# Moving the low half of the expert weight split from VectorE to GpSimd in the mixer's background work

A Trainium2 kernel in raw Bass, reviewed for correctness before it was run.

## The reference

~~~python
import numpy as np
import jax
import jax.numpy as jnp
def _softmax(x, axis=-1):
    return jax.nn.softmax(x, axis=axis)
def _gelu(x):
    return jax.nn.gelu(x, approximate=True)
def _silu(x):
    return jax.nn.silu(x)
def _sigmoid(x):
    return jax.nn.sigmoid(x)
def _layernorm(x, axis=-1, eps=1e-05):
    m = jnp.mean(x, axis=axis, keepdims=True)
    v = jnp.var(x, axis=axis, keepdims=True)
    return (x - m) / jnp.sqrt(v + eps)
def _scatter_add(tgt, idx, src, axis=0):
    return tgt.at[idx].add(src)
def _segment_sum(src, seg, n):
    return jax.ops.segment_sum(src, seg, n)
kernel_name = 'mk_xattn_ffn_d1_seqx_r4_145707'
def setup_inputs(seed: int=0):
    np.random.seed(seed)
    _w = jnp.asarray
    def _rec_inputs():
        import jax
        import jax.numpy as jnp
        _rk = jax.random.key(seed)
        x = -7.109e-05 + 0.9999 * jax.random.normal(jax.random.fold_in(_rk, 1), (4, 512, 512), jnp.float32)
        _lenS = 512 - jax.random.randint(jax.random.fold_in(_rk, 7), (4,), 0, max(1, 512 // 4) + 1, jnp.int32)
        _lenS2 = 512 - jax.random.randint(jax.random.fold_in(_rk, 8), (4,), 0, max(1, 512 // 4) + 1, jnp.int32)
        _ctx_2048P = jax.random.normal(jax.random.fold_in(_rk, 11), (4, 16, 512), jnp.float32)
        _ctx_2048c = jax.random.dirichlet(jax.random.fold_in(_rk, 511), 0.3 * jnp.ones((16,), jnp.float32), (4, 512))
        _ctx_2048t = jnp.einsum('bsk,bkd->bsd', _ctx_2048c, _ctx_2048P)
        _ctx_2048t = _ctx_2048t * jax.lax.rsqrt(jnp.mean(jnp.square(_ctx_2048t)) + 1e-12) * 0.953939
        ctx_2048 = -3.05549e-07 + 0.0199987 * (_ctx_2048t + 0.3 * jax.random.normal(jax.random.fold_in(_rk, 611), (4, 512, 512), jnp.float32))
        return (x, ctx_2048)
    x, ctx_2048 = _rec_inputs()
    def _L0_xattn_setup():
        import jax, jax.numpy as jnp
        import numpy as np
        FP8_MAX = 448.0
        ACT_EPS = 0.0001
        W_EPS = 1e-06
        BLK = 128
        def quant_dequant_act_1x128(x):
            E, M, K = x.shape
            xb = x.reshape(E, M, K // BLK, BLK)
            amax = jnp.max(jnp.abs(xb), axis=-1, keepdims=True)
            safe = jnp.maximum(amax, ACT_EPS)
            q = (xb * (FP8_MAX / safe)).astype(jnp.float8_e4m3fn)
            return (q.astype(jnp.float32) * (safe / FP8_MAX)).reshape(E, M, K)
        def quant_dequant_weight_128x128(w):
            E, N, K = w.shape
            wb = w.reshape(E, N // BLK, BLK, K // BLK, BLK)
            amax = jnp.max(jnp.abs(wb), axis=(2, 4), keepdims=True)
            safe = jnp.maximum(amax, W_EPS)
            q = (wb * (FP8_MAX / safe)).astype(jnp.float8_e4m3fn)
            return (q.astype(jnp.float32) * (safe / FP8_MAX)).reshape(E, N, K)
        key = jax.random.key(seed)
        kx, kw = jax.random.split(key)
        E, M, K, N = (8, 1024, 512, 512)
        x = jax.random.normal(kx, (E, M, K), dtype=jnp.float32)
        weight = jax.random.normal(kw, (E, N, K), dtype=jnp.float32) * 0.02
        return {'x': x, 'weight': weight}
    _L0_xattn_all = _L0_xattn_setup()
    _L0_xattn_in = {k: v for k, v in _L0_xattn_all.items() if k in ()}
    del _L0_xattn_all
    def _L0_ffn_setup():
        import jax, jax.numpy as jnp
        import numpy as np
        ROPE_THETA = 1000000.0
        TOP_K = 2
        def rmsnorm(x, w, eps=1e-06):
            xf = x.astype(jnp.float32)
            n = jax.lax.rsqrt(jnp.mean(xf * xf, axis=-1, keepdims=True) + eps)
            return (xf * n).astype(x.dtype) * w
        def rope_tables(seq_len, head_dim):
            freqs = 1.0 / ROPE_THETA ** (jnp.arange(0, head_dim, 2, dtype=jnp.float32) / head_dim)
            t = jnp.arange(seq_len, dtype=jnp.float32)
            f = jnp.outer(t, freqs)
            return (jnp.cos(f), jnp.sin(f))
        def apply_rope(x, cos, sin):
            half = x.shape[-1] // 2
            x1, x2 = (x[..., :half], x[..., half:])
            c = cos[None, None]
            s = sin[None, None]
            return jnp.concatenate([x1 * c - x2 * s, x2 * c + x1 * s], axis=-1)
        key = jax.random.key(seed)
        ks = jax.random.split(key, 8)
        B, S, D = (2, 512, 512)
        Hq, Hkv, hd = (16, 4, 128)
        E, I = (8, 352)
        sc = 0.02
        return {'hidden': jax.random.normal(ks[0], (B, S, D), jnp.float32), 'attn_norm_w': jnp.ones((D,), jnp.float32), 'q_w': jax.random.normal(ks[1], (Hq * hd, D), jnp.float32) * sc, 'k_w': jax.random.normal(ks[2], (Hkv * hd, D), jnp.float32) * sc, 'v_w': jax.random.normal(ks[3], (Hkv * hd, D), jnp.float32) * sc, 'o_w': jax.random.normal(ks[4], (D, Hq * hd), jnp.float32) * sc, 'q_norm_w': jnp.ones((hd,), jnp.float32), 'k_norm_w': jnp.ones((hd,), jnp.float32), 'ffn_norm_w': jnp.ones((D,), jnp.float32), 'gate_w': jax.random.normal(ks[5], (E, D), jnp.float32) * sc, 'wg': jax.random.normal(ks[6], (E, I, D), jnp.float32) * sc, 'wu': jax.random.normal(ks[7], (E, I, D), jnp.float32) * sc, 'wd': jax.random.normal(jax.random.fold_in(key, 99), (E, D, I), jnp.float32) * sc}
    _L0_ffn_all = _L0_ffn_setup()
    _L0_ffn_in = {k: v for k, v in _L0_ffn_all.items() if k in ('attn_norm_w', 'q_w', 'k_w', 'v_w', 'o_w', 'q_norm_w', 'k_norm_w', 'ffn_norm_w', 'gate_w', 'wg', 'wu', 'wd')}
    del _L0_ffn_all
    return {'x': x, 'ctx_2048': ctx_2048, 'L0_ffn_attn_norm_w': _L0_ffn_in['attn_norm_w'], 'L0_ffn_q_w': _L0_ffn_in['q_w'], 'L0_ffn_k_w': _L0_ffn_in['k_w'], 'L0_ffn_v_w': _L0_ffn_in['v_w'], 'L0_ffn_o_w': _L0_ffn_in['o_w'], 'L0_ffn_q_norm_w': _L0_ffn_in['q_norm_w'], 'L0_ffn_k_norm_w': _L0_ffn_in['k_norm_w'], 'L0_ffn_ffn_norm_w': _L0_ffn_in['ffn_norm_w'], 'L0_ffn_gate_w': _L0_ffn_in['gate_w'], 'L0_ffn_wg': _L0_ffn_in['wg'], 'L0_ffn_wu': _L0_ffn_in['wu'], 'L0_ffn_wd': _L0_ffn_in['wd']}
def reference(x, ctx_2048, L0_ffn_attn_norm_w, L0_ffn_q_w, L0_ffn_k_w, L0_ffn_v_w, L0_ffn_o_w, L0_ffn_q_norm_w, L0_ffn_k_norm_w, L0_ffn_ffn_norm_w, L0_ffn_gate_w, L0_ffn_wg, L0_ffn_wu, L0_ffn_wd):
    import jax
    import jax.numpy as jnp
    def _L0_xattn_ref(x, weight):
        import jax, jax.numpy as jnp
        import numpy as np
        FP8_MAX = 448.0
        ACT_EPS = 0.0001
        W_EPS = 1e-06
        BLK = 128
        def quant_dequant_act_1x128(x):
            E, M, K = x.shape
            xb = x.reshape(E, M, K // BLK, BLK)
            amax = jnp.max(jnp.abs(xb), axis=-1, keepdims=True)
            safe = jnp.maximum(amax, ACT_EPS)
            q = (xb * (FP8_MAX / safe)).astype(jnp.float8_e4m3fn)
            return (q.astype(jnp.float32) * (safe / FP8_MAX)).reshape(E, M, K)
        def quant_dequant_weight_128x128(w):
            E, N, K = w.shape
            wb = w.reshape(E, N // BLK, BLK, K // BLK, BLK)
            amax = jnp.max(jnp.abs(wb), axis=(2, 4), keepdims=True)
            safe = jnp.maximum(amax, W_EPS)
            q = (wb * (FP8_MAX / safe)).astype(jnp.float8_e4m3fn)
            return (q.astype(jnp.float32) * (safe / FP8_MAX)).reshape(E, N, K)
        xq = quant_dequant_act_1x128(x)
        wq = quant_dequant_weight_128x128(weight)
        return jnp.einsum('emk,enk->emn', xq, wq)
    def _L0_ffn_ref(hidden, attn_norm_w, q_w, k_w, v_w, o_w, q_norm_w, k_norm_w, ffn_norm_w, gate_w, wg, wu, wd):
        import jax, jax.numpy as jnp
        import numpy as np
        ROPE_THETA = 1000000.0
        TOP_K = 2
        def rmsnorm(x, w, eps=1e-06):
            xf = x.astype(jnp.float32)
            n = jax.lax.rsqrt(jnp.mean(xf * xf, axis=-1, keepdims=True) + eps)
            return (xf * n).astype(x.dtype) * w
        def rope_tables(seq_len, head_dim):
            freqs = 1.0 / ROPE_THETA ** (jnp.arange(0, head_dim, 2, dtype=jnp.float32) / head_dim)
            t = jnp.arange(seq_len, dtype=jnp.float32)
            f = jnp.outer(t, freqs)
            return (jnp.cos(f), jnp.sin(f))
        def apply_rope(x, cos, sin):
            half = x.shape[-1] // 2
            x1, x2 = (x[..., :half], x[..., half:])
            c = cos[None, None]
            s = sin[None, None]
            return jnp.concatenate([x1 * c - x2 * s, x2 * c + x1 * s], axis=-1)
        B, S, D = hidden.shape
        hd = q_norm_w.shape[0]
        Hq = q_w.shape[0] // hd
        Hkv = k_w.shape[0] // hd
        n_rep = Hq // Hkv
        h = rmsnorm(hidden, attn_norm_w)
        q = (h @ q_w.T).reshape(B, S, Hq, hd)
        k = (h @ k_w.T).reshape(B, S, Hkv, hd)
        v = (h @ v_w.T).reshape(B, S, Hkv, hd)
        q = rmsnorm(q, q_norm_w).transpose(0, 2, 1, 3)
        k = rmsnorm(k, k_norm_w).transpose(0, 2, 1, 3)
        v = v.transpose(0, 2, 1, 3)
        cos, sin = rope_tables(S, hd)
        q = apply_rope(q, cos, sin)
        k = apply_rope(k, cos, sin)
        k = jnp.repeat(k, n_rep, axis=1)
        v = jnp.repeat(v, n_rep, axis=1)
        scale = 1.0 / jnp.sqrt(jnp.float32(hd))
        scores = jnp.einsum('bhqd,bhkd->bhqk', q, k) * scale
        causal = jnp.tril(jnp.ones((S, S), bool))
        scores = jnp.where(causal[None, None], scores, jnp.finfo(scores.dtype).min)
        attn = jnp.einsum('bhqk,bhkd->bhqd', jax.nn.softmax(scores, axis=-1), v)
        attn = attn.transpose(0, 2, 1, 3).reshape(B, S, Hq * hd)
        hidden = hidden + attn @ o_w.T
        h2 = rmsnorm(hidden, ffn_norm_w)
        T = B * S
        E = gate_w.shape[0]
        tok = h2.reshape(T, D)
        probs = jax.nn.softmax(tok @ gate_w.T, axis=-1)
        topv, topi = jax.lax.top_k(probs, TOP_K)
        topw = topv / (jnp.sum(topv, axis=-1, keepdims=True) + 1e-09)
        combine = jnp.zeros((T, E), tok.dtype).at[jnp.arange(T)[:, None], topi].set(topw)
        eg = jnp.einsum('td,eid->eti', tok, wg)
        eu = jnp.einsum('td,eid->eti', tok, wu)
        eo = jnp.einsum('eti,edi->etd', jax.nn.silu(eg) * eu, wd)
        moe_out = jnp.einsum('te,etd->td', combine, eo).reshape(B, S, D)
        return hidden + moe_out
    x = x + _L0_xattn_ref(_layernorm(x, axis=-1), ctx_2048)
    x = x + _L0_ffn_ref(_layernorm(x, axis=-1), L0_ffn_attn_norm_w, L0_ffn_q_w, L0_ffn_k_w, L0_ffn_v_w, L0_ffn_o_w, L0_ffn_q_norm_w, L0_ffn_k_norm_w, L0_ffn_ffn_norm_w, L0_ffn_gate_w, L0_ffn_wg, L0_ffn_wu, L0_ffn_wd)
    return x
_drawn_inputs = setup_inputs
def setup_inputs(seed=0):
    import zlib
    import numpy as np
    out = dict(_drawn_inputs(seed))
    spreads = {'L0_ffn_attn_norm_w': (1.0, 0.6),
     'L0_ffn_q_norm_w': (1.0, 0.6),
     'L0_ffn_k_norm_w': (1.0, 0.6),
     'L0_ffn_ffn_norm_w': (1.0, 0.6)}
    factors = {'L0_ffn_gate_w': 4.244, 'L0_ffn_wg': 3.793, 'L0_ffn_wu': 3.727, 'L0_ffn_wd': 3.713}
    for name, (base, spread) in spreads.items():
        noise = np.random.default_rng([zlib.crc32(name.encode()), seed]).standard_normal(out[name].shape)
        drawn = base * np.exp(spread * noise) if base else spread * noise
        out[name] = jnp.asarray(drawn.astype(out[name].dtype))
    for name, factor in factors.items():
        out[name] = (out[name] * factor).astype(out[name].dtype)
    return out
~~~

## The kernel before

This version passed the check below.

Parts that the change does not touch are left out, as marked.

~~~python
import concourse.bass as bass
from concourse import mybir
from contextlib import ExitStack
F32 = mybir.dt.float32
F32R = mybir.dt.float32r
BF16 = mybir.dt.bfloat16
U32 = mybir.dt.uint32
I32 = mybir.dt.int32
ALU = mybir.AluOpType
ACT = mybir.ActivationFunctionType
AX = mybir.AxisListType
B, S, D = 4, 512, 512
P = 128
NT = B * S // P
TT = S // P
KC = D // P
HD = 128
HQ, HKV = 16, 4
G = HQ // HKV
E, I = 8, 352
IC = -(-I // P)
IP = IC * P
CH = 512
FP8_MAX = 448.0
RSQRT_MAGIC = float(0x5F3759DF)
EXPONENT_BITS = 0x7F800000
FP8_LEAST_NORMAL = 2.0 ** -6
FP8_ROUND = 1.5 * 2.0 ** 20
SPLITS = ((0, 0), (0, 1), (1, 0))
ROW = D + 3
# ... lines 31 to 49 left out
def build(nc, x, ctxT, w_attn, wqkvo, qn, kn, cos, sin, w_ffn, gate, wexp, ident_d, mask_d, dispf_d, disph_d, out):
    with ExitStack() as ctx:
        ident = ctx.enter_context(nc.sbuf_tensor("ident", [P, P], F32))
        logits = ctx.enter_context(nc.sbuf_tensor("logits", [P, NT, E], F32))
        wx_dram = nc.dram_tensor("wx_scratch", (E, 2, P, ECOLS), F32, kind="Internal").ap()
        row_dram = nc.dram_tensor("row_scratch", (B * S, ROW), F32, kind="Internal").ap()
        wcolf, extra = ctx.enter_context(nc.sbuf_tensor("wcolf", [P, KC], F32)), ctx.enter_context(nc.sbuf_tensor("extra", [P, NT, 3], F32))
        last_acc = ctx.enter_context(nc.sbuf_tensor("last_acc", [P, TT, D], F32))
        x2_saved, hid_added = ctx.enter_context(nc.semaphore("x2_saved")), ctx.enter_context(nc.semaphore("hid_added"))
        mixer(nc, x, ctxT, w_attn, wqkvo, wexp, wx_dram, qn, kn, cos, sin, w_ffn, gate, ident_d, mask_d, ident, logits, wcolf, extra, last_acc, x2_saved, hid_added,
              row_dram, out)
        we = ctx.enter_context(nc.sbuf_tensor("we", [P, RING_WE * 2 * ECOLS], F32R))
        ecum = ctx.enter_context(nc.sbuf_tensor("ecum", [P, E], I32))
        gu_in, dn_in = ([ctx.enter_context(nc.semaphore(f"{n}{i}")) for i in range(RING_WE)] for n in ("gu_in", "dn_in"))
# ... lines 64 to 70 left out
        idg, ids, eoff, eneed = (ctx.enter_context(nc.sbuf_tensor(n, [P, NTP], I32)) for n in ("idg", "ids", "eoff", "eneed"))
        first, second = (ctx.enter_context(nc.sbuf_tensor(n, [P, NTP], F32)) for n in ("first", "second"))
        xg = [ctx.enter_context(nc.sbuf_tensor(f"xg{i}", [P, ROW], F32)) for i in range(NG)]
        x_in = [ctx.enter_context(nc.semaphore(f"xg_in{i}")) for i in range(NG)]
        dispatch(nc, dispf_d, disph_d, load_expert, logits, idg, ids, first, second, eoff, eneed, ecum, extra, xg, x_in, x2_saved, row_dram, out)
        experts(nc, load_expert, we, gu_in, dn_in, ident, idg, ids, first, second, eoff, eneed, ecum, xg, x_in, last_acc, hid_added, row_dram, out)
FILL = {(0, 1): (('u', 4),),
# ... lines 78 to 88 left out
FRONT = ({(0, 1): (('cm', 0), ('cs', 0)),
# ... lines 90 to 117 left out
FRONT_FIRST = ({}, {}, {(3, 3): [("ht", 3)]}, {})
ROUTE = {(0, 1): (('rs', 0), ('rs', 1)),
# ... lines 120 to 126 left out
ROUTE_FIRST = {(3, 3): [("rl", 3)]}
SPLIT_Q = {(2, 1): (('wq', 0), ('wq', 1), ('wq', 2)),
           (3, 1): (('wq', 3), ('wq', 4), ('wq', 5))}
SPLIT_O = {(0, 1): (('wo', 0),),
           (1, 1): (('wo', 1), ('wo', 2), ('wo', 3))}
SPLIT_E = [(0, 2), (0, 3), (1, 1), (1, 2), (1, 3), (2, 1), (2, 2), (2, 3), (3, 1), (3, 2)]
FIRST_E = 5
GU = 2 * I
ECOLS = KC * GU + IC * D
PIECES = [(k * GU + u * I, I, k) for k in range(KC) for u in range(2)] + [(KC * GU + n * IP, IP, None) for n in range(IC * D // IP)]
NPIECE = E * len(PIECES)
RING_E = 2
NIT = B * HKV
NORM_STEPS = 4
NEWTON_STEPS = 11
RING_X = 3
RING_W = 3
RAW = ([("q", j, c) for j in range(3) for c in range(6)] + [("o", 0, c) for c in range(G)] + [("q", 3, c) for c in range(6)]
       + [("o", j, c) for j in range(1, HKV) for c in range(G)])
NRAW = len(RAW)
RING_A = 6
LAG = 2
# ... lines 149 to 173 left out
def mixer(nc, x, ctxT, w_attn, wqkvo, wexp, wx_dram, qn, kn, cos, sin, w_ffn, gate_d, ident_d, mask_d, ident, logits, wcolf, extra, last_acc,
          x2_saved, hid_added, row_dram, out):
    with ExitStack() as ctx:
        def sb(name, shape, dt=F32):
            return ctx.enter_context(nc.sbuf_tensor(name, shape, dt))
        def sem(name):
            return ctx.enter_context(nc.semaphore(name))
        NCH, QKV = 10, 6
        R = G * HD + HD
        H = HD // 2
        KEYS = [(q + 1) * P for q in range(TT)]
        P_AT = [sum(KEYS[:q]) for q in range(TT)]
        QS = [S - j * P for j in range(TT)]
        PT_AT = [sum(QS[:j]) for j in range(TT)]
        ws_dram = nc.dram_tensor("ws_scratch", (HKV, 2, P, NCH * CH), F32, kind="Internal").ap()
# ... lines 189 to 196 left out
        ehi = [sb(f"ehi{i}", [P, IP], F32R) for i in range(RING_E)]
        hT = [sb(f"hT_{n}", [P, KC, S], F32R) for n in ("hi", "lo")]
        rot = [sb(f"rot{i}", [P, R]) for i in range(2)]
        r = sb("r", [P, TT, R])
        qT = [sb(f"qT_{n}", [P, G, S], F32R) for n in ("hi", "lo")]
        kT = [[sb(f"kT{i}_{n}", [P, S], F32R) for n in ("hi", "lo")] for i in range(2)]
        v = [sb(f"v{i}", [P, TT, HD]) for i in range(LAG + 1)]
        prob = [sb(f"prob{i}", [P, sum(KEYS)]) for i in range(LAG + 1)]
        pT = sb("pT", [P, sum(QS)])
        aT = [sb(f"aT_{n}", [P, RING_A, S], F32R) for n in ("hi", "lo")]
        ssum, rn = sb("ssum", [P, TT, G + 1]), sb("rn", [P, TT, G + 1])
        n1, n2, n15 = (sb(n, [P, TT * (G + 1)]) for n in ("n1", "n2", "n15"))
        nscale = [sb(f"nscale{i}", [P, TT, G]) for i in range(2)]
        bias, total, rtotal = sb("bias", [P, G * TT]), sb("total", [P, G * TT]), sb("rtotal", [P, G * TT])
        NB = KC * TT
# ... lines 212 to 227 left out
        hrow = {"q": tables_at[:, 4 * HD:5 * HD], "k": tables_at[:, 5 * HD:6 * HD]}
        wneg = {"q": tables_at[:, 6 * HD:6 * HD + H], "k": tables_at[:, 6 * HD + H:7 * HD]}
        zero = tables_at[:, 7 * HD:7 * HD + H]
        bank = [ctx.enter_context(nc.psum_tensor(f"bank{i}", [P, S], F32)) for i in range(8)]
        AUX, SC, PT, PV = 2, 3, 5, 7
        TR = (PT, PT + 1, AUX, PT, AUX)
        FIRST_T, FIRST_P = (PT, PT + 1, AUX, PV), (0, 1, SC, SC + 1)
        const_in, table_in, table_step = sem("const_in"), sem("table_in"), sem("table_step")
        stage_in = [sem(f"stage_in{i}") for i in range(RING_W)]
        wq_in, wkv_in, wo_in = ([sem(f"{n}{i}") for i in range(2)] for n in ("wq_in", "wkv_in", "wo_in"))
        q_saved, kv_saved, o_saved = ([sem(f"{n}{i}") for i in range(2)] for n in ("q_saved", "kv_saved", "o_saved"))
        ehi_saved, elo_saved = [sem(f"ehi_saved{i}") for i in range(RING_E)], [sem(f"elo_saved{i}") for i in range(RING_W)]
        exp_hi, exp_lo = sem("exp_hi"), sem("exp_lo")
        wqkv_hi, wqkv_lo, wo_hi, wo_lo = sem("wqkv_hi"), sem("wqkv_lo"), sem("wo_hi"), sem("wo_lo")
        projq, projkv = sem("projq"), sem("projkv")
        q_squared, kv_squared = sem("q_squared"), sem("kv_squared")
        q_rotated, kv_rotated, rope_added, k_ready = sem("q_rotated"), sem("kv_rotated"), sem("rope_added"), sem("k_ready")
        qk_tr, qk_hi, qk_lo = sem("qk_tr"), sem("qk_hi"), sem("qk_lo")
        scored, biased, exp_done, inverted = sem("scored"), sem("biased"), sem("exp_done"), sem("inverted")
        prob_ready, prob3_ready, norm_seed, norm_done, pool_own = (sem(n) for n in ("prob_ready", "prob3_ready", "norm_seed", "norm_done", "pool_own"))
        pt_tr, pt_copied, pv_step = sem("pt_tr"), sem("pt_copied"), sem("pv_step")
        at_hi, at_lo, o_done, o_added = sem("at_hi"), sem("at_lo"), sem("o_done"), sem("o_added")
        dve_own = sem("dve_own")
        x_in, c_in = [sem(f"x_in{t}") for t in range(TT)], [sem(f"c_in{k}") for k in range(KC)]
        camax_done, callmax_done, cinv_ready, cv_ready, cr_ready, cd_ready = (sem(n) for n in (
# ... lines 253 to 264 left out
        def wqkv(j, i):
            return aT[i] if j == 0 else w[i]
        def wq(j, i, k):
            return wqkv(j, i)[:, k, :]
        def wkv(j, i, k):
# ... lines 270 to 274 left out
        def tr_bank(f, t):
            return bank[AUX] if f else bank[FIRST_T[t]]
        def wo(i, h):
            return w[i][:, QKV + h, :]
        def pieces(c):
# ... lines 280 to 283 left out
        def _(sp):
# ... lines 285 to 297 left out
            def load_raw(n):
                kind, j, c = RAW[n]
                if n >= RING_W:
# ... lines 301 to 303 left out
                    else:
                        sp.wait_ge(wo_lo, G * oj + oc + 1)
                sp.dma_start(stage[n % RING_W], wqkvo[j, c if kind == "q" else QKV + c, :, :]).then_inc(stage_in[n % RING_W], 16)
            def load_exp(m):
                n = NRAW + m
                if m < RING_W:
                    sp.wait_ge(wo_lo, NIT - RING_W + m + 1)
                else:
                    sp.wait_ge(elo_saved[n % RING_W], 16 * ((m - RING_W) // RING_W + 1))
                e, (at, cols, _) = m // len(PIECES), PIECES[m % len(PIECES)]
                sp.dma_start(stage[n % RING_W][:, 0:cols], wexp[e, :, at:at + cols]).then_inc(stage_in[n % RING_W], 16)
            def save_exp(m):
                e, (at, cols, _) = m // len(PIECES), PIECES[m % len(PIECES)]
                sp.wait_ge(exp_hi, m + 1)
                sp.dma_start(wx_dram[e, 0, :, at:at + cols], ehi[m % RING_E][:, 0:cols].bitcast(F32)).then_inc(ehi_saved[m % RING_E], 16)
                sp.wait_ge(exp_lo, m + 1)
                sp.dma_start(wx_dram[e, 1, :, at:at + cols], stage[(NRAW + m) % RING_W][:, 0:cols]).then_inc(elo_saved[(NRAW + m) % RING_W], 16)
            def save_split(g, lo, hi, saved):
                for i in range(2):
                    sp.dma_start(ws_dram[g, i, :, lo * CH:hi * CH], (wqkv(g, i) if hi <= QKV else w[i])[:, lo:hi, :].rearrange("p c n -> p (c n)").bitcast(F32)).then_inc(saved[i], 16)
            def load_split(g, lo, hi, saved, landed):
                for i in range(2):
                    sp.wait_ge(saved[i], 16 * HKV if lo >= QKV else 16 * (HKV - 1))
                    if g == 0 and hi <= QKV:
                        sp.wait_ge(first_saved[i], 32)
                    sp.dma_start(w[i][:, lo:hi, :].rearrange("p c n -> p (c n)").bitcast(F32), ws_dram[g, i, :, lo * CH:hi * CH]).then_inc(landed[i], 16)
            def load_q(j):
                sp.wait_ge(projq, TT * j)
# ... lines 332 to 366 left out
            for it in range(NIT):
# ... lines 368 to 386 left out
                for h in range(G):
                    for place in range(1, 4):
                        for kind, m in units(it, h, place):
                            if kind == "ew":
                                save_exp(m)
                                if m + RING_W < NPIECE:
                                    load_exp(m + RING_W)
                        if (h, place) == (0, 3) and g == 2 and b + 1 < B:
                            save_x1(b + 1)
# ... lines 396 to 405 left out
                if it == FIRST_E - 1:
                    for m in range(RING_W):
                        load_exp(m)
            save_x2(B - 1)
            sp.wait_ge(x1_saved, 16 * TT * B)
            for i in range(RING_E):
                sp.wait_ge(ehi_saved[i], 16 * ((NPIECE - i + RING_E - 1) // RING_E))
            for i in range(RING_W):
                sp.wait_ge(elo_saved[i], 16 * ((NPIECE - (i - NRAW) % RING_W + RING_W - 1) // RING_W))
        @block.gpsimd
        def _(pool):
            def column_maxima(f):
                pool.wait_ge(camax_done, KC * (f + 1))
                nc.gpsimd.partition_all_reduce(camaxall[:, :], camax[:, :], P, bass.bass_isa.ReduceOp.max).then_inc(callmax_done, 1)
            def add_hidden(b):
                pool.wait_ge(x1_saved, 16 * TT * (b + 1))
                pool.wait_ge(o_added, TT * HKV * (b + 1))
                pool.dma_start(out[b * S:(b + 1) * S, :].rearrange("(t p) d -> p t d", p=P), acc[b % RING_X][:, :, :], accum_op=ALU.add).then_inc(hid_added, 16)
            def add_rope(j, t):
                if j == 0:
                    pool.wait_ge(kv_rotated, t + 1)
                    nc.gpsimd.tensor_tensor(r[:, t, G * HD:R], r[:, t, G * HD:R], rot[t % 2][:, G * HD:R], ALU.add).then_inc(rope_added, 1)
                    return
                pool.wait_ge(kv_rotated, TT * j + t + 1)
                nc.gpsimd.tensor_tensor(r[:, t, :], r[:, t, :], rot[t % 2][:, :], ALU.add).then_inc(rope_added, 1)
            def add_first(t):
                pool.wait_ge(q_rotated, t + 1)
                nc.gpsimd.tensor_tensor(r[:, t, 0:G * HD], r[:, t, 0:G * HD], rot[t % 2][:, 0:G * HD], ALU.add).then_inc(first_added, 1)
            def newton(j):
                own = Steps(pool, pool_own, 1 + NEWTON_STEPS * (j - 1))
                y, half = rn[:, :, :].rearrange("p t h -> p (t h)"), ssum[:, :, :].rearrange("p t h -> p (t h)")
                pool.wait_ge(norm_seed, j + 1)
                for i in range(3):
                    own.chain(nc.gpsimd.tensor_tensor(n1[:, :], y, y, ALU.mult))
                    own.chain(nc.gpsimd.tensor_tensor(n2[:, :], n1[:, :], half, ALU.mult))
                    own.chain(nc.gpsimd.tensor_tensor(n1[:, :], n15[:, :], n2[:, :], ALU.subtract))
                    if i < 2:
                        own.chain(nc.gpsimd.tensor_tensor(y, y, n1[:, :], ALU.mult))
                nc.gpsimd.tensor_tensor(y, y, n1[:, :], ALU.mult).then_inc(norm_done, 1)
                assert own.n == NEWTON_STEPS
            def normalise(it, h, q):
                pool.wait_ge(inverted, 16 * it + 4 * h + q + 1)
                p = prob[(G * it + h) % (LAG + 1)][:, P_AT[q]:P_AT[q] + KEYS[q]]
                nc.gpsimd.tensor_tensor(p, p, rtotal[:, 4 * h + q:4 * h + q + 1].broadcast_to([P, KEYS[q]]), ALU.mult).then_inc(prob_ready, 1)
            def tables():
                pool.wait_ge(table_in, 16 * 3)
                pool.wait_ge(const_in, 16 * 6)
                pool.wait_ge(cr_ready, KC)
                nc.gpsimd.tensor_copy(mask[:, :], mask_sb[:, :])
                nc.gpsimd.memset(zero, 0.0).then_inc(table_step, 1)
                pool.wait_ge(table_step, 1)
                for n in "qk":
                    nc.gpsimd.tensor_tensor(wneg[n], zero, hrow[n][:, H:HD], ALU.subtract).then_inc(table_step, 1)
                pool.wait_ge(table_step, 3)
                c3, s3 = cos_sb.rearrange("p (t h) -> p t h", h=H), sin_sb.rearrange("p (t h) -> p t h", h=H)
                for n in "qk":
                    for a in range(2):
                        sl = slice(a * H, (a + 1) * H)
                        other = hrow[n][:, 0:H] if a else wneg[n]
                        nc.gpsimd.tensor_tensor(tab[n, "c"][:, :, sl], c3, hrow[n][:, sl].unsqueeze(1).broadcast_to([P, TT, H]), ALU.mult).then_inc(table_step, 1)
                        nc.gpsimd.tensor_tensor(tab[n, "s"][:, :, sl], s3, other.unsqueeze(1).broadcast_to([P, TT, H]), ALU.mult).then_inc(table_step, 1)
            nc.gpsimd.memset(n15[:, :], 1.5).then_inc(pool_own, 1)
            tables()
            for t in range(TT):
                add_first(t)
            for t in range(TT):
                add_rope(0, t)
            for it in range(NIT):
                b, g = divmod(it, HKV)
                work = {"kv": lambda t: add_rope(it + 1, t), "n": lambda _: newton(it + 1), "cm": lambda _: column_maxima(b + 1)}
                if g == 1 and b:
                    add_hidden(b - 1)
                for h in range(G):
                    normalise(it, h, 0)
                    normalise(it, h, 1)
                    for kind, i in units(it, h, 1):
                        if kind in work:
                            work[kind](i)
                    normalise(it, h, 2)
                    for place in (2, 3):
                        for kind, i in units(it, h, place):
                            if kind in work:
                                work[kind](i)
        @block.tensor
        def _(pe):
# ... lines 491 to 554 left out
            def route(rb, t):
# ... lines 556 to 559 left out
                last.then_inc(rl_done, 1)
            def project(j, t, kv):
                b = j // HKV
                if j == 0:
# ... lines 564 to 566 left out
                if t == 0 and j < HKV:
                    pe.wait_ge(wqkv_lo, QKV * j + (QKV if kv else KC))
                elif t == 0:
                    for i in range(2):
                        pe.wait_ge(wkv_in[i] if kv else wq_in[i], 16 * (j - HKV + 1))
                need(pe, kv_rotated if kv else q_rotated, TT * j + t if j else t - 1)
                if t == 0:
# ... lines 574 to 577 left out
                for k in range(KC):
                    for n, (a, c) in enumerate(SPLITS):
                        last = nc.tensor.matmul(o, hT[a][:, k, t * P:(t + 1) * P], wkv(j, c, k) if kv else wq(j, c, k),
                                                start=(k == 0 and n == 0), stop=(k == KC - 1 and n == 2))
                last.then_inc(projkv if kv else projq, 1)
            def transpose_qk(j, i):
                it = j - 1
# ... lines 585 to 710 left out
        def _(act):
# ... lines 712 to 760 left out
            def hi_qkv(j, c):
                n = RAW.index(("q", j, c))
                act.wait_ge(stage_in[n % RING_W], 16 * (n // RING_W + 1))
                if j >= 2:
                    act.wait_ge(projq if c < KC else projkv, TT * j)
                    act.wait_ge(q_saved[0] if c < KC else kv_saved[0], 16 * (j - 1))
                for sl, scale_w in pieces(c):
                    last = nc.scalar.activation(wqkv(j, 0)[:, c, sl], stage[n % RING_W][:, sl], ACT.Copy, scale=scale_w)
                last.then_inc(wqkv_hi, 1)
            def hi_o(j, c):
                n = RAW.index(("o", j, c))
                act.wait_ge(stage_in[n % RING_W], 16 * (n // RING_W + 1))
                need(act, o_done, TT * j)
                need(act, o_saved[0], 16 * j)
                nc.scalar.activation(w[0][:, QKV + c, :], stage[n % RING_W], ACT.Copy).then_inc(wo_hi, 1)
            def hi_exp(m):
                n, (_, cols, k) = NRAW + m, PIECES[m % len(PIECES)]
                act.wait_ge(stage_in[n % RING_W], 16 * (n // RING_W + 1))
                if m == 0:
                    act.wait_ge(table_in, 16 * 3)
                if m >= RING_E:
                    act.wait_ge(ehi_saved[m % RING_E], 16 * (m // RING_E))
                o, i = ehi[m % RING_E][:, 0:cols], stage[n % RING_W][:, 0:cols]
                if k is None:
                    nc.scalar.activation(o, i, ACT.Copy).then_inc(exp_hi, 1)
                else:
                    nc.scalar.activation(o, i, ACT.Copy, scale=wcolf[:, k:k + 1]).then_inc(exp_hi, 1)
            def square_rows(rb, t):
                act.wait_ge(o_added, TT * (HKV * (rb + 1) - 1) + t + 1)
                act.wait_ge(xt_done, TT * min(rb + 3, B))
                if rb:
                    act.wait_ge(rms_ready, rb)
                need(act, squared, TT * rb + t - 1)
                nc.scalar.activation(xw[t % 2][:, :], acc[rb % RING_X][:, t, :], ACT.Square, accum_out=rms_in[:, t:t + 1]).then_inc(squared, 1)
            def last_copy(t):
# ... lines 796 to 924 left out
        def _(dve):
# ... lines 926 to 958 left out
            def first_spread():
                dve.wait_ge(cm_turned, 1)
                nc.vector.tensor_reduce(cmx[:, :], bank[PV][0:NB, 0:P], AX.X, ALU.max).then_inc(cm_row, 1)
                dve.wait_ge(cm_row, 1)
                nc.vector.tensor_copy(cmb[:, :], cmx[:, :].broadcast_to([NB, P])).then_inc(cm_spread, 1)
            def round_fp8(z):
                own.chain(nc.vector.tensor_scalar(xm[:, :].bitcast(U32), z.bitcast(U32), EXPONENT_BITS, None, ALU.bitwise_and))
# ... lines 966 to 1020 left out
            def lo_h(f, t):
                dve.wait_ge(hhi_ready, TT * f + t + 1)
                sl = slice(t * P, (t + 1) * P)
                nc.vector.tensor_tensor(hT[1][:, :, sl], tr_bank(f, t)[:, :].rearrange("p (k n) -> p k n", n=P), hT[0][:, :, sl].bitcast(F32),
                                        ALU.subtract).then_inc(hlo_ready, 1)
            def lo_qkv(j, c):
                n = RAW.index(("q", j, c))
                dve.wait_ge(wqkv_hi, QKV * j + c + 1)
                if j >= 2:
                    dve.wait_ge(q_saved[1] if c < KC else kv_saved[1], 16 * (j - 1))
                for sl, scale_w in pieces(c):
                    last = nc.vector.scalar_tensor_tensor(wqkv(j, 1)[:, c, sl], stage[n % RING_W][:, sl], scale_w, wqkv(j, 0)[:, c, sl].bitcast(F32),
                                                          ALU.mult, ALU.subtract)
                last.then_inc(wqkv_lo, 1)
            def lo_o(j, c):
                n = RAW.index(("o", j, c))
                dve.wait_ge(wo_hi, G * j + c + 1)
                need(dve, o_saved[1], 16 * j)
                nc.vector.tensor_tensor(w[1][:, QKV + c, :], stage[n % RING_W], w[0][:, QKV + c, :].bitcast(F32),
                                        ALU.subtract).then_inc(wo_lo, 1)
            def lo_exp(m):
                n, (_, cols, k) = NRAW + m, PIECES[m % len(PIECES)]
                dve.wait_ge(exp_hi, m + 1)
                o, i, hi = raw[n % RING_W][:, 0:cols], stage[n % RING_W][:, 0:cols], ehi[m % RING_E][:, 0:cols].bitcast(F32)
                if k is None:
                    nc.vector.tensor_tensor(o, i, hi, ALU.subtract).then_inc(exp_lo, 1)
                else:
                    nc.vector.scalar_tensor_tensor(o, i, wcolf[:, k:k + 1], hi, ALU.mult, ALU.subtract).then_inc(exp_lo, 1)
            def route_norm(rb):
                dve.wait_ge(squared, TT * (rb + 1))
                rows = slice(rb * TT, (rb + 1) * TT)
                own.chain(nc.vector.tensor_scalar(rms_in[:, :], rms_in[:, :], 1.0 / D, 1e-6, ALU.mult, ALU.add))
                rsqrt(nc, own.chain, rms[:, rows], rms_in[:, :], t1[:, :], t2[:, :])
                dve.sem_inc(rms_ready, 1)
            def keep_logits(rb, t):
                n = TT * rb + t
                dve.wait_ge(rl_done, n + 1)
                nc.vector.tensor_scalar(logits[:, n, :], bank[AUX][:, 0:E], extra[:, n, 0:1], None, ALU.mult).then_inc(lg_ready, 1)
            def rotate(j, t, kv):
                n, at, heads, name = (kv_bank(j, t)[:, 0:HD], G * HD, 1, "k") if kv else (q_bank(j, t)[:, :], 0, G, "q")
                src = n.rearrange("p (h d) -> p h d", h=heads)
                if kv:
                    dve.wait_ge(kv_squared, TT * j + t + 1)
                    if j == 0:
# ... lines 1065 to 1075 left out
                c, s = tab[name, "c"][:, t, :], tab[name, "s"][:, t, :]
                nc.vector.tensor_tensor(o, src, c.unsqueeze(1).broadcast_to([P, heads, HD]), ALU.mult)
                nc.vector.tensor_tensor(o2[:, :, 0:H], src[:, :, H:HD], s[:, 0:H].unsqueeze(1).broadcast_to([P, heads, H]), ALU.mult)
                last = nc.vector.tensor_tensor(o2[:, :, H:HD], src[:, :, 0:H], s[:, H:HD].unsqueeze(1).broadcast_to([P, heads, H]), ALU.mult)
                last.then_inc(kv_rotated if kv else q_rotated, 1)
            def rest_kv(j, t):
                rotate(j, t, True)
            def start_norms(j):
                b = j // HKV
                flat, u = ssum[:, :, :].rearrange("p t h -> p (t h)"), n1[:, :]
                own.chain(nc.vector.scalar_tensor_tensor(ssum[:, :, :], ssum[:, :, :], 0.5 / HD,
                                                         hms[:, b * TT:(b + 1) * TT].unsqueeze(2).broadcast_to([P, TT, G + 1]), ALU.mult, ALU.add))
                own.chain(nc.vector.tensor_scalar(u.bitcast(U32), flat.bitcast(U32), 1, None, ALU.logical_shift_right))
                nc.vector.tensor_scalar(rn[:, :, :].rearrange("p t h -> p (t h)").bitcast(I32), u.bitcast(I32), -1.0,
# ... lines 1090 to 1098 left out
            def apply_norms(j):
                dve.wait_ge(norm_done, j + 1)
                dve.wait_ge(rope_added, TT * (j + 1))
                k = r[:, :, G * HD:R]
                nc.vector.tensor_tensor(k, k, rn[:, :, G:G + 1].broadcast_to([P, TT, HD]), ALU.mult).then_inc(k_ready, 1)
                own.chain(nc.vector.tensor_scalar(nscale[j % 2][:, :, :], rn[:, :, 0:G], -HD ** -0.5, None, ALU.mult))
            def maxima(it, h, q):
# ... lines 1106 to 1117 left out
            def lo_attn(s):
                dve.wait_ge(at_hi, s + 1)
                if s == 0:
                    dve.wait_ge(first_saved[1], 32)
                nc.vector.tensor_tensor(aT[1][:, s % RING_A, :], bank[PV][:, :], aT[0][:, s % RING_A, :].bitcast(F32), ALU.subtract).then_inc(at_lo, 1)
            def lo_qk(j, i):
                dve.wait_ge(qk_hi, (G + 1) * j + i + 1)
                hi, lo = (kT[j % 2][0][:, :], kT[j % 2][1][:, :]) if i == 0 else (qT[0][:, i - 1, :], qT[1][:, i - 1, :])
                nc.vector.tensor_tensor(lo, bank[TR[i]][:, :], hi.bitcast(F32), ALU.subtract).then_inc(qk_lo, 1)
            def add_output(o, t):
                dve.wait_ge(o_done, TT * o + t + 1)
# ... lines 1129 to 1146 left out
            dve.wait_ge(const_in, 16 * 6)
            for c in range(RING_W):
                lo_qkv(0, c)
            for t in range(TT):
                add_product(0, t)
            sum_norm(0)
            lo_qkv(0, 3)
            for t in range(TT):
                lo_h(0, t)
            hidden_norm(0)
            lo_qkv(0, 4)
            lo_qkv(0, 5)
            dve.wait_ge(table_in, 16 * 3)
            nc.vector.tensor_tensor(gate[:, :, :], gate[:, :, :], wcolf[:, :].unsqueeze(2).broadcast_to([P, KC, E]), ALU.mult).then_inc(gate_ready, 1)
            dve.wait_ge(table_step, 11)
            for t in range(TT):
                rotate(0, t, False)
                lo_qkv(1, t)
            for t in range(TT):
                rest_kv(0, t)
# ... lines 1167 to 1169 left out
            for i in range(G):
                lo_qk(0, i)
            lo_qkv(1, 4)
            lo_qkv(1, 5)
            for it in range(NIT):
                b, g = divmod(it, HKV)
                work = {"q": lambda t: rotate(it + 1, t, False), "kv": lambda t: rest_kv(it + 1, t), "o": lambda t: add_output(it - 1, t),
                        "t": lambda i: lo_qk(it + 1, i), "u": lambda i: lo_qk(it, i),
                        "n": lambda _: start_norms(it + 1), "m": lambda _: apply_norms(it + 1),
                        "xb": lambda t: rows_stats(b + 1, t), "xn": lambda _: rows_norm(b + 1), "xa": lambda t: row_scales(b + 1, t),
                        "xr": lambda t: round_rows(b + 1, t), "cm": lambda _: ctx_maxima(b + 1), "cs": lambda _: ctx_scales(b + 1),
                        "cr": lambda k: round_ctx(b + 1, k), "xp": lambda t: add_product(b + 1, t), "yn": lambda _: sum_norm(b + 1),
                        "yr": lambda _: hidden_norm(b + 1), "ht": lambda t: lo_h(b + 1, t),
                        "rn": lambda _: route_norm(b - 1), "rl": lambda t: keep_logits(b - 1, t),
                        "wq": lambda c: lo_qkv(it + 2, c), "wo": lambda c: lo_o(it - 1, c), "ew": lo_exp}
                def fill(h, place):
                    for kind, i in units(it, h, place):
                        if kind in work:
                            work[kind](i)
                for h in range(G):
                    s = G * it + h - LAG
                    maxima(it, h, 0)
                    maxima(it, h, 1)
                    invert(it, h, 0)
                    invert(it, h, 1)
                    maxima(it, h, 2)
                    fill(h, 1)
# ... lines 1197 to 1209 left out
            nc.vector.tensor_tensor(logits[:, NT - TT:NT, :], bank[PV][:, 0:TT * E].rearrange("p (t e) -> p t e", e=E),
                                    rms[:, NT - TT:NT].unsqueeze(2).broadcast_to([P, TT, E]), ALU.mult).then_inc(lg_ready, TT)
            dve.wait_ge(lg_ready, NT)
NTILE = B * S * 2 // P + E - 1
NTP = 40
RING_WE = 4
ROUND23 = 1.5 * 2.0 ** 23
NG = 4
EARLY = 2
def dispatch(nc, dispf_d, disph_d, load_expert, logits, idg, ids, first, second, eoff, eneed, ecum, extra, xg, x_in, x2_saved, row_dram, out):
    with ExitStack() as ctx:
        def sb(name, shape, dt=F32):
            return ctx.enter_context(nc.sbuf_tensor(name, shape, dt))
        def sem(name):
            return ctx.enter_context(nc.semaphore(name))
        JT = 2 * NT
# ... lines 1226 to 1243 left out
        pos = ctx.enter_context(nc.psum_tensor("pos", [P, E * NT], F32))
        tot = ctx.enter_context(nc.psum_tensor("tot", [P, E], F32))
        rps = ctx.enter_context(nc.psum_tensor("rps", [P, 2 * NTP], F32))
# ... lines 1247 to 1266 left out
        def _(pool):
            nc.gpsimd.memset(zrow[:, :], 0.0).then_inc(zeroed, 1)
            nc.gpsimd.memset(onesb[:, :], 1.0).then_inc(consts, 1)
            nc.gpsimd.memset(one8[:, :], 1.0).then_inc(consts, 1)
            pool.wait_ge(consts, 2)
            pool.wait_ge(extra_saved, 16)
# ... lines 1273 to 1277 left out
        def _(act):
            act.wait_ge(shifted, 1)
            nc.scalar.activation(prob[:, :, :], prob[:, :, :], ACT.Exp).then_inc(exped, 1)
            act.wait_ge(h_in, 16)
            nc.scalar.activation(iotas[:, :, :], iotab.unsqueeze(2).broadcast_to([P, P, JT]), ACT.Copy).then_inc(spread, 1)
            act.wait_ge(weighed, 2)
            act.dma_start(row_dram[:, RMS:ROW].rearrange("(t p) d -> p t d", p=P), extra[:, :, :]).then_inc(extra_saved, 16)
# ... lines 1285 to 1297 left out
        def _(dve):
            own = Steps(dve, own_sem)
            row = [P, NT, E]
            V = nc.vector
# ... lines 1302 to 1309 left out
            own.chain(V.tensor_reduce(top[:, :], logits[:, :, :], AX.X, ALU.max))
            V.tensor_tensor(prob[:, :, :], logits[:, :, :], wide(top), ALU.subtract).then_inc(shifted, 1)
            dve.wait_ge(exped, 1)
            own.chain(V.tensor_reduce(den[:, :], prob[:, :, :], AX.X, ALU.add))
# ... lines 1314 to 1320 left out
            own.chain(V.tensor_tensor_scan(incl[:, :], reset_f, chT[:, :], 0.0, ALU.mult, ALU.add))
            V.tensor_tensor(excl[:, :], incl[:, :], chT[:, :], ALU.subtract).then_inc(counted, 1)
            own.chain(V.tensor_tensor(den[:, :], best[0][:, :], best[1][:, :], ALU.add))
            own.chain(V.tensor_scalar(den[:, :], den[:, :], 1e-9, None, ALU.add))
# ... lines 1325 to 1353 left out
            for c in range(2):
                some = slice(c * NT, (c + 1) * NT)
                V.tensor_tensor(oh[:, :, some], iotas[:, :, some], lob[:, some].unsqueeze(1).broadcast_to([P, P, NT]), ALU.is_equal).then_inc(onehots, 1)
            own.chain(V.tensor_tensor(ge[:, :, :], tile_no.unsqueeze(2).broadcast_to([P, NTP, E]),
                                      cum[:, :].unsqueeze(1).broadcast_to([P, NTP, E]), ALU.is_ge))
# ... lines 1359 to 1376 left out
DISPF_COLS = 2 * E * NT + 2 + NTP
DISPH_COLS = 2 * P + 2 * NT + NTP * 2 * NT
def experts(nc, load_expert, we, gu_in, dn_in, ident, idg, ids, first, second, eoff, eneed, ecum, xg, x_in, last_acc, hid_added, row_dram, out):
    with ExitStack() as ctx:
        def sb(name, shape, dt=F32):
            return ctx.enter_context(nc.sbuf_tensor(name, shape, dt))
        def sem(name):
            return ctx.enter_context(nc.semaphore(name))
# ... lines 1385 to 1390 left out
        xtr = ctx.enter_context(nc.psum_tensor("xtr", [P, D], F32))
        gu = [[ctx.enter_context(nc.psum_tensor(f"gu{i}_{u}", [P, D], F32)) for u in range(2)] for i in range(2)]
        htr = ctx.enter_context(nc.psum_tensor("htr", [P, D], F32))
        dn = [ctx.enter_context(nc.psum_tensor(f"dn{i}", [P, D], F32)) for i in range(2)]
# ... lines 1395 to 1527 left out
        def _(dve):
            def lo_x(i):
# ... lines 1530 to 1532 left out
                nc.vector.tensor_tensor(xT[1][i % 2][:, :, :], xtr[:, :].rearrange("p (k n) -> p k n", n=P), xT[0][i % 2][:, :, :].bitcast(F32),
                                        ALU.subtract).then_inc(xT_ready, 1)
            def slot_weight(i):
                if i >= 2:
# ... lines 1537 to 1546 left out
            for i in range(NTILE):
# ... lines 1548 to 1557 left out
                nc.vector.tensor_tensor(hT[1][i % 2][:, :, :], htr[:, 0:IP].rearrange("p (c n) -> p c n", n=P), hT[0][i % 2][:, :, :].bitcast(F32),
                                        ALU.subtract).then_inc(hT_ready, 1)
                slot_weight(i)
def kernel(x, ctx_2048, L0_ffn_attn_norm_w, L0_ffn_q_w, L0_ffn_k_w, L0_ffn_v_w, L0_ffn_o_w, L0_ffn_q_norm_w, L0_ffn_k_norm_w,
# ... lines 1562 to 1586 left out
    dispf = np.concatenate([
        every * reset.reshape(1, -1), every * np.tile(E - np.arange(E, dtype=f), NT)[None, :], p[:, None], B * S + p[:, None],
# ... lines 1589 to 1604 left out
    args = [nc.dram_tensor(n, a.shape, mybir.dt.from_np(a.dtype), kind="ExternalInput").ap() for n, a in arrays.items()]
    out = nc.dram_tensor("out", (B * S + P, D), F32, kind="ExternalOutput").ap()
# ... lines 1607 to 1610 left out
~~~

## The change

The mixer splits each expert weight piece into a rounded high part, written by ScalarE, and a remainder, and saves both to DRAM for the expert phase. This change moves the remainder from VectorE to GpSimd, so that VectorE keeps its time for the attention work. VectorE's fused multiply and subtract becomes two GpSimd instructions, an in-place scale of the staged piece and a subtract, joined by a new semaphore `exp_scaled`. ScalarE also gains a wait on `exp_lo` before it reuses a slot of the two-deep `ehi` ring.

~~~diff
--- before.py
+++ after.py
@@ -236,9 +236,9 @@
         stage_in = [sem(f"stage_in{i}") for i in range(RING_W)]
         wq_in, wkv_in, wo_in = ([sem(f"{n}{i}") for i in range(2)] for n in ("wq_in", "wkv_in", "wo_in"))
         q_saved, kv_saved, o_saved = ([sem(f"{n}{i}") for i in range(2)] for n in ("q_saved", "kv_saved", "o_saved"))
         ehi_saved, elo_saved = [sem(f"ehi_saved{i}") for i in range(RING_E)], [sem(f"elo_saved{i}") for i in range(RING_W)]
-        exp_hi, exp_lo = sem("exp_hi"), sem("exp_lo")
+        exp_hi, exp_lo, exp_scaled = sem("exp_hi"), sem("exp_lo"), sem("exp_scaled")
         wqkv_hi, wqkv_lo, wo_hi, wo_lo = sem("wqkv_hi"), sem("wqkv_lo"), sem("wo_hi"), sem("wo_lo")
         projq, projkv = sem("projq"), sem("projkv")
         q_squared, kv_squared = sem("q_squared"), sem("kv_squared")
         q_rotated, kv_rotated, rope_added, k_ready = sem("q_rotated"), sem("kv_rotated"), sem("rope_added"), sem("k_ready")
@@ -430,8 +430,16 @@
                 nc.gpsimd.tensor_tensor(r[:, t, :], r[:, t, :], rot[t % 2][:, :], ALU.add).then_inc(rope_added, 1)
             def add_first(t):
                 pool.wait_ge(q_rotated, t + 1)
                 nc.gpsimd.tensor_tensor(r[:, t, 0:G * HD], r[:, t, 0:G * HD], rot[t % 2][:, 0:G * HD], ALU.add).then_inc(first_added, 1)
+            def lo_exp(m):
+                n, (_, cols, k) = NRAW + m, PIECES[m % len(PIECES)]
+                pool.wait_ge(exp_hi, m + 1)
+                o, i, hi = raw[n % RING_W][:, 0:cols], stage[n % RING_W][:, 0:cols], ehi[m % RING_E][:, 0:cols].bitcast(F32)
+                if k is not None:
+                    nc.gpsimd.tensor_tensor(i, i, wcolf[:, k:k + 1].broadcast_to([P, cols]), ALU.mult).then_inc(exp_scaled, 1)
+                    pool.wait_ge(exp_scaled, m // len(PIECES) * 2 * KC + m % len(PIECES) + 1)
+                nc.gpsimd.tensor_tensor(o, i, hi, ALU.subtract).then_inc(exp_lo, 1)
             def newton(j):
                 own = Steps(pool, pool_own, 1 + NEWTON_STEPS * (j - 1))
                 y, half = rn[:, :, :].rearrange("p t h -> p (t h)"), ssum[:, :, :].rearrange("p t h -> p (t h)")
                 pool.wait_ge(norm_seed, j + 1)
@@ -471,9 +479,9 @@
             for t in range(TT):
                 add_rope(0, t)
             for it in range(NIT):
                 b, g = divmod(it, HKV)
-                work = {"kv": lambda t: add_rope(it + 1, t), "n": lambda _: newton(it + 1), "cm": lambda _: column_maxima(b + 1)}
+                work = {"kv": lambda t: add_rope(it + 1, t), "n": lambda _: newton(it + 1), "cm": lambda _: column_maxima(b + 1), "ew": lo_exp}
                 if g == 1 and b:
                     add_hidden(b - 1)
                 for h in range(G):
                     normalise(it, h, 0)
@@ -779,8 +787,9 @@
                 if m == 0:
                     act.wait_ge(table_in, 16 * 3)
                 if m >= RING_E:
                     act.wait_ge(ehi_saved[m % RING_E], 16 * (m // RING_E))
+                    act.wait_ge(exp_lo, m - RING_E + 1)
                 o, i = ehi[m % RING_E][:, 0:cols], stage[n % RING_W][:, 0:cols]
                 if k is None:
                     nc.scalar.activation(o, i, ACT.Copy).then_inc(exp_hi, 1)
                 else:
@@ -1037,16 +1046,8 @@
                 dve.wait_ge(wo_hi, G * j + c + 1)
                 need(dve, o_saved[1], 16 * j)
                 nc.vector.tensor_tensor(w[1][:, QKV + c, :], stage[n % RING_W], w[0][:, QKV + c, :].bitcast(F32),
                                         ALU.subtract).then_inc(wo_lo, 1)
-            def lo_exp(m):
-                n, (_, cols, k) = NRAW + m, PIECES[m % len(PIECES)]
-                dve.wait_ge(exp_hi, m + 1)
-                o, i, hi = raw[n % RING_W][:, 0:cols], stage[n % RING_W][:, 0:cols], ehi[m % RING_E][:, 0:cols].bitcast(F32)
-                if k is None:
-                    nc.vector.tensor_tensor(o, i, hi, ALU.subtract).then_inc(exp_lo, 1)
-                else:
-                    nc.vector.scalar_tensor_tensor(o, i, wcolf[:, k:k + 1], hi, ALU.mult, ALU.subtract).then_inc(exp_lo, 1)
             def route_norm(rb):
                 dve.wait_ge(squared, TT * (rb + 1))
                 rows = slice(rb * TT, (rb + 1) * TT)
                 own.chain(nc.vector.tensor_scalar(rms_in[:, :], rms_in[:, :], 1.0 / D, 1e-6, ALU.mult, ALU.add))
@@ -1180,9 +1181,9 @@
                         "xr": lambda t: round_rows(b + 1, t), "cm": lambda _: ctx_maxima(b + 1), "cs": lambda _: ctx_scales(b + 1),
                         "cr": lambda k: round_ctx(b + 1, k), "xp": lambda t: add_product(b + 1, t), "yn": lambda _: sum_norm(b + 1),
                         "yr": lambda _: hidden_norm(b + 1), "ht": lambda t: lo_h(b + 1, t),
                         "rn": lambda _: route_norm(b - 1), "rl": lambda t: keep_logits(b - 1, t),
-                        "wq": lambda c: lo_qkv(it + 2, c), "wo": lambda c: lo_o(it - 1, c), "ew": lo_exp}
+                        "wq": lambda c: lo_qkv(it + 2, c), "wo": lambda c: lo_o(it - 1, c)}
                 def fill(h, place):
                     for kind, i in units(it, h, place):
                         if kind in work:
                             work[kind](i)
~~~

## The check

The check is the build for the chip, then a run in the instruction-level simulator with its race detector on. The run must end, and the outputs must be finite and agree with the reference within bounds. The ways it can end:

A. it passes
B. a data race: two accesses to the same memory (SBUF, PSUM or DRAM) that nothing orders, a PSUM bank conflict among them
C. a semaphore race: a wait that different increments can meet, or an increment or clear that is not ordered with a wait and can change what the wait sees
D. deadlock or hang: instructions wait on each other for ever, whether the build finds the cycle, the simulator stops, or the run times out
E. NaN or inf turns up in an output or on the way
F. wrong values: finite, but they differ from the reference by more than the check allows
G. a read of memory that was never written or still holds another tile's data, or an access out of bounds
H. the build refuses the kernel: no space, an operand or instruction that the hardware rules do not allow, or a check of the builder such as low-precision accumulation
I. the chip stops the program with an error

## The review, before the run

**`ehi` ring (two slots).** ScalarE writes it; SP's save DMA and now GpSimd read it.
- Piece m overwrites the slot of piece m-2. The save is covered by `act.wait_ge(ehi_saved[m % RING_E], 16 * (m // RING_E))`.
- The GpSimd read is covered by the new `act.wait_ge(exp_lo, m - RING_E + 1)`. The target m-1 is the count once `lo_exp(0..m-2)` are done, so it is exact.
- Without this line the `stage` chain would order only piece m-3, so the wait is needed.

**`stage`/`raw` ring (three slots).** The load DMA writes a slot and ScalarE reads it. GpSimd then scales it in place, subtracts into it, and the low save reads it.
- ScalarE's read precedes the in-place scale through `pool.wait_ge(exp_hi, m + 1)`. That increment sits on the activation that did the reading, so the high part never sees a scaled input.
- Load to GpSimd is ordered transitively through `stage_in` and `exp_hi`.
- The save waits for `exp_lo >= m + 1`, and only the final subtract increments `exp_lo`. The next load of the slot waits for `elo_saved`.
- The first three loads wait for `wo_lo` at 14, 15 and 16. Pieces 40, 41 and 42 reuse the slots of raw pieces 37, 38 and 39, the last three "o" entries, so VectorE's `lo_o` reads are over.

**`exp_scaled` arithmetic.** `PIECES` has 2·KC = 8 scaled entries, then 3·512/384 = 4 unscaled ones, 12 per expert.
- After a scaled piece m the count is (m // 12)·8 + m % 12 + 1, which is what the wait asks for. Piece 12 waits for 9; the last scaled piece waits for 64.
- GpSimd is the only incrementer and the only waiter. The wait also makes the GpSimd read-after-write safe.

**`exp_lo`.** One increment per piece, 96 in all, from one engine. VectorE's `"ew"` entry is gone, so nothing is counted twice; `fill` skips kinds it does not know.

**`wcolf`.** GpSimd passed `pool.wait_ge(table_in, 16 * 3)` in `tables()` long before the first piece. ScalarE relies on the same count.

**Deadlock.** `hi_exp(m)` now needs `lo_exp(m-2)`.
- By `SPLIT_E` the tightest pairs lie within one head: place (1,3) needs (1,1), and (2,3) needs (2,1).
- GpSimd at (h,1) first needs `normalise(it, h, 0)` and `normalise(it, h, 1)`. These need VectorE's inverts, which follow the first two exponentials of that head.
- VectorE already ran its place-1 fill after those inverts and waited there for ScalarE's `hi_exp`, so the old schedule implies the same order.
- Place (2,1) needs (1,2), hence `normalise` of (1,2), from the previous head.
- `add_hidden` at the start of g == 1 waits for outputs added during g == 0, before any piece of its own iteration.
- SP still blocks on `exp_lo` at the same unit, and load m is issued at unit m-3. ScalarE's and SP's hidden loop order is the part not shown.

**Lost transitive order.** VectorE no longer waits on `exp_hi`, and SP no longer learns VectorE's progress from `exp_lo`. Iterations 0–4 and 15 have no expert pieces and use much of the same machinery, so a hidden reliance is unlikely. It cannot be excluded for once-only reuse, such as batch 3 in the `acc` ring.

**Operands.** Everything is in SBUF. The broadcast second input has the form already used in `normalise`; in-place fp32 is already used in `add_rope`. Column counts are 352 or 384, within the 512-wide stage. `raw` appears to be float32r, so the subtract may be a GpSimd write of that dtype, which no visible GpSimd instruction does.

**Numerics.** The product is rounded to fp32 before the subtract, an error near 2^-24 of the weight. That is negligible beside the split.

**Least trust.** The float32r output on GpSimd, then the hidden orderings that used to pass through VectorE.

A 0.82, B 0.05, C 0.01, D 0.04, E 0.005, F 0.02, G 0.01, H 0.04, I 0.005.

Forecast: A.

## The result

The version passed the check. It also gave the right result on a Trainium2 chip.

## An earlier try

An earlier version of this change failed with a data race:

~~~text
RaceCondition: Single-core race (core 0)
WRITE(ehi0) without proper synchronization with prior op READ(ehi0) which is Pool instruction #178, but this WRITE is only synchronized with Pool instructions through #172.
Prior Instruction I-1349 :  PL TensorTensor wait:S[exp_scaled]>=1 out=[dt.float32r@stage1_set:[[512, 128], [1, 352]]] in=[dt.float32@stage1_set:[[512, 128], [1, 352]], dt.float32@ehi0_set:[[384, 128], [1, 352]]] op=AluOpType.subtract  update:S[exp_lo]++1
Current Instruction I-10006 : ACT Activation wait:S[ehi_saved0]>=16 out=[dt.float32r@ehi0_set:[[384, 128], [1, 352]]] in=[dt.float32@stage0_set:[[512, 128], [1, 352]], 0, dt.float32@wcolf_set+1:[[4, 128], [1, 1]], 0] func=ActivationFunctionType.Copy  update:S[exp_hi]++1
~~~

From that version to this one:

~~~diff
--- before.py
+++ after.py
@@ -782,18 +782,19 @@
                 need(act, o_saved[0], 16 * j)
                 nc.scalar.activation(w[0][:, QKV + c, :], stage[n % RING_W], ACT.Copy).then_inc(wo_hi, 1)
             def hi_exp(m):
                 n, (_, cols, k) = NRAW + m, PIECES[m % len(PIECES)]
                 act.wait_ge(stage_in[n % RING_W], 16 * (n // RING_W + 1))
                 if m == 0:
                     act.wait_ge(table_in, 16 * 3)
                 if m >= RING_E:
                     act.wait_ge(ehi_saved[m % RING_E], 16 * (m // RING_E))
+                    act.wait_ge(exp_lo, m - RING_E + 1)
                 o, i = ehi[m % RING_E][:, 0:cols], stage[n % RING_W][:, 0:cols]
                 if k is None:
                     nc.scalar.activation(o, i, ACT.Copy).then_inc(exp_hi, 1)
                 else:
                     nc.scalar.activation(o, i, ACT.Copy, scale=wcolf[:, k:k + 1]).then_inc(exp_hi, 1)
             def square_rows(rb, t):
                 act.wait_ge(o_added, TT * (HKV * (rb + 1) - 1) + t + 1)
                 act.wait_ge(xt_done, TT * min(rb + 3, B))
                 if rb:
~~~

## Which parts matter

Each of these was run through the same check:

- the change without its part at lines 1041 to 1048 (from `def lo_exp(m):`) of the kernel before: passed the check

## Why

**The `ehi` ring.** ScalarE writes a slot; SP's save DMA and now GpSimd's subtract read it. The save was already covered by `act.wait_ge(ehi_saved[m % RING_E], 16 * (m // RING_E))`. That semaphore rises when the DMA is complete and says nothing of GpSimd's read of the same piece.

The new line `act.wait_ge(exp_lo, m - RING_E + 1)` covers GpSimd. `exp_lo` rises once per piece, on the subtract that reads `ehi`, so a count of m-1 means that pieces 0 to m-2 have been read.

The earlier try lacked only this line and raced, so the line is necessary. In the message, `ehi_saved0>=16` requires m even and m // 2 = 1, so the write is piece 2. `exp_scaled>=1` comes from piece 0, so the read is piece 0's subtract. The stages agree: NRAW is 40, so piece 0 uses stage 40 % 3 = 1 and piece 2 uses stage 0, as printed. ScalarE was ordered behind Pool only through #172, and the reader was #178.

No visible chain closes that gap, and the race shows that no hidden one does for piece 2. The load of piece m waits on `elo_saved` of piece m-3, and the first three loads wait only on `wo_lo`. SP saves pieces in order, so its save of piece m-2's high part follows `exp_lo` of piece m-3 and no later piece. The three-deep ring is one piece too slack for the two-deep one.

The kernel before had no such wait and passed with VectorE as the reader. Some order between ScalarE and VectorE must have supplied it; the likely source is ScalarE's attention waits on VectorE, but those lines are left out.

**The in-place scale.** GpSimd overwrites `stage`, which ScalarE also reads, with the scaled weights. `pool.wait_ge(exp_hi, m + 1)` orders the two, since `exp_hi` rises on the activation that read the slot. Scaling before that wait would race and could apply `wcolf` twice to the high half (not run).

**`exp_lo` on the last write.** Both `save_exp` and the `ehi` wait rely on it. Put on the scale instead, it would release the low save and the `ehi` slot before the subtract (not run).

**`exp_scaled` counts.** PIECES has 2·KC = 8 scaled entries and 4 unscaled, 12 per expert. The wait `m // len(PIECES) * 2 * KC + m % len(PIECES) + 1` gives 9 at piece 12, the ninth scaled piece. A plain `m + 1` would ask for 13 after nine increments. GpSimd is the only incrementer and would wait on itself for ever (not run).

**Stage reuse.** Pieces 0 to 2 take the slots of raw pieces 37 to 39. Their loads wait for `wo_lo` at 14, 15 and 16, the counts after those slots' `lo_o` reads. Later loads wait for the low save.

**Removed code.** The run that kept VectorE's `def lo_exp(m):` passed. With `"ew"` gone from VectorE's table nothing there calls it, so its removal changes no instruction.

**Not settled.** No run left out the `exp_scaled` wait, so whether the check demands it is unknown. Nor is it shown which left-out order protected `ehi` before.

## On a chip

The version also gave the right result on a Trainium2 chip, so correctness is no longer left to the simulator alone, though one reported result does not cover every timing. Whether the move saves time is not shown. The Trainium skill's SBUF page says a GpSimd instruction reading SBUF and a VectorE instruction with two SBUF inputs contend for a shared port under an exclusive lock, so the new GpSimd work may stall VectorE or be stalled by it.

## The review in hindsight

The forecast was right. The deciding step was "Without this line the `stage` chain would order only piece m-3, so the wait is needed." The earlier try's race is that gap, with piece 2's write against piece 0's read. The `exp_scaled` arithmetic was also worked out at the place where the scaled count and the piece number diverge.

One argument was weaker than its conclusion. On deadlock the review says "VectorE already ran its place-1 fill after those inverts and waited there for ScalarE's `hi_exp`, so the old schedule implies the same order." That wait makes VectorE follow ScalarE's place-1 activation. It does not put ScalarE's place-3 activation behind that head's first exponentials, which the new wait needs.

A firmer reason was at hand. The kernel before passed the race detector although `hi_exp` had no visible wait on VectorE's `ehi` read. ScalarE's later overwrite was therefore already ordered behind VectorE's place-1 `lo_exp`, and so behind the inverts and exponentials that come first there. The review did say that ScalarE's loop order was not visible.

The float32r output on GpSimd was a fair doubt. The earlier try's message shows Pool executing that subtract, and the final run closes it.

## What to carry to other kernels

When work moves from one engine to another, list every buffer it reads and ask what orders the next overwrite behind the new reader; an order that came free from other waits on the old engine need not hold for the new one. A semaphore that reports a DMA's read of a slot covers that reader and whatever the DMA was ordered behind; it does not cover another engine's read of the slot that the DMA did not wait for. Where rings of different depth serve the same pieces, work out how far back each chain reaches: here the three-deep stage chain reached piece m-3, while the two-deep `ehi` ring needed m-2.
